# A change to a kernel

A Trainium2 kernel in raw Bass. Each change is traced through the code before it is run; then its result is given, and at the end why.

## The inputs

The reference program's inputs, by name, type and shape:

~~~text
x: float32 [32, 128, 128]
itok_B_0_2: int32 [32]
itok_B_0_7: int32 [32]
L0_cond_w1_nr: float32 [128, 128]
L0_cond_b1_nr: float32 [128]
L0_cond_w2_nr: float32 [128, 128]
L0_cond_b2_nr: float32 [128]
L0_cond_w1_tsr: float32 [128, 128]
L0_cond_b1_tsr: float32 [128]
L0_cond_w2_tsr: float32 [128, 128]
L0_cond_b2_tsr: float32 [128]
L0_cond_w1_sr: float32 [128, 256]
L0_cond_b1_sr: float32 [256]
L0_cond_w2_sr: float32 [256, 128]
L0_cond_b2_sr: float32 [128]
L0_cond_w3_sr: float32 [128, 128]
L0_cond_b3_sr: float32 [128]
L0_cond_gamma: float32 [128]
L0_cond_beta: float32 [128]
L1_cond_Wi: float32 [8, 128, 512]
L1_cond_bi: float32 [8, 512]
L1_cond_Wo: float32 [8, 512, 128]
L1_cond_bo: float32 [8, 128]
L1_cond_gamma: float32 [8, 128]
L1_cond_beta: float32 [8, 128]
~~~

## The kernel

This version passes the check below.

~~~python
from contextlib import ExitStack
import concourse.bass as bass
from concourse import mybir
P = 128
G = 4
ALU = mybir.AluOpType
ACT = mybir.ActivationFunctionType
F32 = mybir.dt.float32
I32 = mybir.dt.int32
EPS0 = 1e-5
EPS1 = 1e-12
def conditional_then_expert_layers(nc, x, indices, w0, rows0, cols0_dram, wi, wo, b_hid_dram, rows1, out):
    N, S, H = x.shape
    _, E, I = wi.shape
    NG = N // G
    KI = I // P
    BR = 4
    SR = 2
    LEAD = 3
    SLOTS = 8
    ALONE = N - G
    assert S == P and H == P and I == 4 * P and NG == 8
    assert w0.shape == (H, 9 * H) and rows0.shape == (5 * H,) and rows1.shape == (3 * E * H,)
    with ExitStack() as ctx:
        def sb(name, shape, dt=F32):
            return ctx.enter_context(nc.sbuf_tensor(name, shape, dt))
        def psum(name, shape):
            return ctx.enter_context(nc.psum_tensor(name, shape, F32))
        def sem(name):
            return ctx.enter_context(nc.semaphore(name))
        ident = sb("ident", [P, P])
        raw_idx = sb("raw_idx", [1, 2, N], I32)
        idx_tmp = sb("idx_tmp", [1, 2, N], I32)
        branch = sb("branch", [1, N], I32)
        expert_of = sb("expert_of", [1, N], I32)
        first_of = sb("first_of", [1, 3 * G], I32)
        tok = sb("tok", [P, N, H])
        n_tok = sb("n_tok", [P, 2, G, H])
        x1T = sb("x1T", [P, N, S])
        w_in = sb("w_in", [P, 4, H])
        w_first = sb("w_first", [P, 3, G, H])
        w_last = sb("w_last", [P, BR, H])
        w_mid = sb("w_mid", [P, 2, H])
        gb0_row = sb("gb0_row", [P, 2, H])
        cols0 = sb("cols0", [P, 7])
        SR_LO, SR_HI, MID, GAMMA, BETA = range(2, 7)
        b_fin = sb("b_fin", [P, BR])
        b_last = sb("b_last", [P, BR, H])
        w_hid = sb("w_hid", [P, SLOTS, I])
        wo_sb = sb("wo_sb", [P, E, KI, H])
        wo_early = sb("wo_early", [P, G, KI, H])
        b_hid = sb("b_hid", [P, E, KI])
        bo_row = sb("bo_row", [P, E, H])
        g1_row = sb("g1_row", [P, E, H])
        be1_row = sb("be1_row", [P, E, H])
        xT = sb("xT", [P, 2, G, S])
        h_lo = sb("h_lo", [P, 2, G, S])
        h_hi = sb("h_hi", [P, 2, G, S])
        h_fin = sb("h_fin", [P, 2, G, S])
        hidT = sb("hidT", [P, 2, KI, S])
        stats0 = sb("stats0", [P, G, 6])
        mv0 = sb("mv0", [P, 2, G, 2])
        var0 = sb("var0", [P, 2, G])
        rstd0 = sb("rstd0", [P, 2, G])
        stats1 = sb("stats1", [P, 2, 6])
        mv1 = sb("mv1", [P, 2, 2, 2])
        var1 = sb("var1", [P, 2, 2])
        rstd1 = sb("rstd1", [P, 2, 2])
        eps0 = sb("eps0", [P, G])
        eps1 = sb("eps1", [P, 2])
        gelu_fetched = sb("gelu_fetched", [P, 1])
        minus_half = sb("minus_half", [P, G])
        p_t = psum("p_t", [P, G, S])
        p_lo = psum("p_lo", [P, G, S])
        p_hi = psum("p_hi", [P, G, S])
        p_last = psum("p_last", [P, G, H])
        p_hid = [psum(f"p_hid{k}", [P, G, S]) for k in range(2)]
        p_out = [psum(f"p_out{k}", [P, G, H]) for k in range(2)]
        at_xT = [p_t, p_hid[0], p_t, p_out[1]] + [p_t] * (NG - 4)
        at_xT_0b = p_hid[1]
        at_lo = [p_lo, p_out[0]] + [p_lo] * (NG - 2)
        at_hi = [p_hi, p_out[1]] + [p_hi] * (NG - 2)
        at_last_0b = p_hid[1]
        at_end = [bank[:, 0, :] for bank in (p_out[0], p_lo, p_hi, p_last)]
        idx_loaded = sem("idx_loaded")
        x0_loaded = [sem(f"x0_loaded{k}") for k in range(2)]
        x_loaded = [None] + [sem(f"x_loaded{k}") for k in range(1, NG)]
        w_in_loaded = sem("w_in_loaded")
        w_hi_loaded = sem("w_hi_loaded")
        w_mid_loaded = sem("w_mid_loaded")
        w_last_loaded = sem("w_last_loaded")
        w_first_loaded = [sem(f"w_first_loaded{k}") for k in range(3)]
        w_hid_loaded = [sem(f"w_hid_loaded{k}") for k in range(SLOTS)]
        cols0_loaded = sem("cols0_loaded")
        b_last_loaded = sem("b_last_loaded")
        gb0_loaded = sem("gb0_loaded")
        b_hid_loaded = sem("b_hid_loaded")
        wo_loaded = sem("wo_loaded")
        wo_early_loaded = [sem(f"wo_early_loaded{k}") for k in range(G)]
        bo_loaded = sem("bo_loaded")
        rows_loaded = sem("rows_loaded")
        zeroed = sem("zeroed")
        ident_made = sem("ident_made")
        idx_step = sem("idx_step")
        idx_ready = sem("idx_ready")
        b_fin_ready = sem("b_fin_ready")
        w_first_copied = sem("w_first_copied")
        xT_done = sem("xT_done")
        xT_copied = sem("xT_copied")
        xT_copied_by_dve = sem("xT_copied_by_dve")
        first_done = sem("first_done")
        hi_done = sem("hi_done")
        lo_ready = sem("lo_ready")
        hi_ready = sem("hi_ready")
        mid_passed = sem("mid_passed")
        fin_ready = sem("fin_ready")
        last_done = sem("last_done")
        xb_ready = sem("xb_ready")
        y_ready = sem("y_ready")
        stats0_ready = sem("stats0_ready")
        mv0_ready = sem("mv0_ready")
        var0_ready = sem("var0_ready")
        rstd0_ready = sem("rstd0_ready")
        n_ready = sem("n_ready")
        residual_ready = sem("residual_ready")
        x1T_done = sem("x1T_done")
        x1T_copied = sem("x1T_copied")
        bo_ready = sem("bo_ready")
        biased = sem("biased")
        hid_done = sem("hid_done")
        hidT_ready = sem("hidT_ready")
        o_done = sem("o_done")
        r_ready = sem("r_ready")
        stats1_ready = sem("stats1_ready")
        mv1_ready = sem("mv1_ready")
        var1_ready = sem("var1_ready")
        var1_alone_ready = sem("var1_alone_ready")
        rstd1_ready = sem("rstd1_ready")
        centred = sem("centred")
        y1_ready = sem("y1_ready")
        scaled_by_act = sem("scaled_by_act")
        y1_by_pool = sem("y1_by_pool")
        stored = sem("stored")
        registers = {}
        def load_values(eng, name, src, first, count, top):
            for k in range(count):
                if f"{name}{k}" not in registers:
                    registers[f"{name}{k}"] = eng.alloc_register(f"{name}{k}")
            regs = [registers[f"{name}{k}"] for k in range(count)]
            eng.load(regs, src[0:1, first:first + count])
            return regs, [eng.snap(r, min_val=0, max_val=top) for r in regs]
        block = ctx.enter_context(nc.Block())
        def row(ap, first, n):
            return ap[first:first + n].rearrange("(a n) -> a n", a=1).broadcast_to([P, n])
        def flat(t):
            return t.rearrange("p a h -> p (a h)")
        def group(t, n):
            return t[:, n * G:(n + 1) * G, :]
        ZEROED = 6
        @block.sync
        def _(sp):
            def token_major(first, count):
                return x[first:first + count].rearrange("n s h -> s n h")
            def load_x(n):
                sp.dma_start(group(tok, n), token_major(n * G, G)).then_inc(x_loaded[n], 16)
            def load_w_first(n):
                _, br = load_values(sp, "sp_br", branch, n * G, G, BR - 1)
                if n >= 3:
                    sp.wait_ge(first_done, n - 2)
                for j in range(G):
                    sp.dma_start(w_first[:, n % 3, j, :], w0[:, bass.ds(br[j] * H, H)]).then_inc(w_first_loaded[n % 3], 16)
            def load_w_hid(first, count):
                _, ex = load_values(sp, "sp_ex", expert_of, first, count, E - 1)
                for j in range(count):
                    i = first + j
                    if i >= SLOTS:
                        sp.wait_ge(hid_done, i - SLOTS + 1)
                    sp.dma_start(w_hid[:, i % SLOTS, :], flat(wi[:, bass.ds(ex[j], 1), :])).then_inc(w_hid_loaded[i % SLOTS], 16)
                return ex
            def load_wo_early(first, ex):
                for j, e in enumerate(ex):
                    sp.dma_start(wo_early[:, first + j:first + j + 1], wo[:, bass.ds(e, 1)]).then_inc(wo_early_loaded[first + j], 16)
            def store(first, count, ready=None):
                sp.wait_ge(y1_ready, ready or first + count)
                sp.dma_start(out[first:first + count].rearrange("n s h -> s n h"), tok[:, first:first + count, :]).then_inc(stored, 16)
            for k in range(2):
                sp.dma_start(tok[:, 2 * k:2 * k + 2, :], token_major(2 * k, 2)).then_inc(x0_loaded[k], 16)
            load_x(1)
            sp.dma_start(flat(b_last[:, 0:3, :]), row(rows0, 0, 3 * H)).then_inc(b_last_loaded, 16)
            sp.dma_start(flat(w_mid[:]), w0[:, 7 * H:9 * H]).then_inc(w_mid_loaded, 16)
            load_x(2)
            sp.dma_start(flat(w_last[:, 0:3, :]), w0[:, 4 * H:7 * H]).then_inc(w_last_loaded, 16)
            sp.wait_ge(idx_ready, 1)
            ex = load_w_hid(0, 2)
            sp.dma_start(b_hid[:], b_hid_dram).then_inc(b_hid_loaded, 16)
            load_x(3)
            sp.dma_start(flat(gb0_row[:]), row(rows0, 3 * H, 2 * H)).then_inc(gb0_loaded, 16)
            sp.dma_start(flat(bo_row[:]), row(rows1, 0, E * H)).then_inc(bo_loaded, 16)
            load_wo_early(0, ex)
            ex = load_w_hid(2, 2)
            load_wo_early(2, ex)
            load_w_first(3)
            for k, t in enumerate((g1_row, be1_row)):
                sp.dma_start(flat(t[:]), row(rows1, (k + 1) * E * H, E * H)).then_inc(rows_loaded, 16)
            load_x(4)
            load_w_hid(4, 2)
            sp.dma_start(wo_sb[:], wo).then_inc(wo_loaded, 16)
            load_w_hid(6, 2)
            load_w_first(4)
            load_x(5)
            load_w_first(5)
            load_x(6)
            load_x(7)
            for g in range(NG):
                if g + 6 < NG:
                    load_w_first(g + 6)
                if g + 2 < NG:
                    load_w_hid((g + 2) * G, G)
                if 1 <= g < NG - 1:
                    store((g - 1) * G, G)
            store((NG - 2) * G, G)
            sp.wait_ge(y1_by_pool, 1)
            store(N - 4, 2, N - 3)
            store(N - 2, 1, N - 2)
            store(N - 1, 1, N - 1)
            sp.wait_ge(stored, 16 * (NG - 1 + 3))
        @block.gpsimd
        def _(pool):
            nc.gpsimd.memset(ident[:], 0.0).then_inc(zeroed, 1)
            pool.wait_ge(zeroed, 1)
            nc.gpsimd.affine_select(out=ident[:], in_=ident[:], compare_op=ALU.not_equal, fill=1.0, base=0,
                                    pattern=[[-1, P]], channel_multiplier=1).then_inc(ident_made, 1)
            nc.gpsimd.memset(eps0[:], EPS0).then_inc(zeroed, 1)
            nc.gpsimd.memset(b_last[:, 3, :], 0.0).then_inc(zeroed, 1)
            nc.gpsimd.memset(w_last[:, 3, :], 0.0).then_inc(zeroed, 1)
            nc.gpsimd.memset(minus_half[:], -0.5).then_inc(zeroed, 1)
            nc.gpsimd.memset(eps1[:], EPS1).then_inc(zeroed, 1)
            pool.wait_ge(zeroed, ZEROED)
            def add_last_bias(n):
                _, br = load_values(pool, "pool_br", branch, n * G, G, BR - 1)
                pool.wait_ge(xT_done, 2 * n + 2)
                for j in range(G):
                    at = tok[:, n * G + j:n * G + j + 1, :]
                    nc.gpsimd.tensor_tensor(out=at, in0=at, in1=b_last[:, bass.ds(br[j], 1), :], op=ALU.add).then_inc(xb_ready, 1)
            def invert_deviation0(n):
                par = n % 2
                pool.wait_ge(mv0_ready, n * G + G)
                nc.gpsimd.tensor_tensor(out=var0[:, par, :], in0=mv0[:, par, :, 1], in1=eps0[:], op=ALU.add).then_inc(var0_ready, 2)
                pool.wait_ge(var0_ready, 2 * n + 2)
                nc.gpsimd.tensor_tensor(out=rstd0[:, par, :], in0=var0[:, par, :], in1=minus_half[:], op=ALU.pow).then_inc(rstd0_ready, 2)
            def invert_deviation0_of_pair(p):
                js = slice(2 * p, 2 * p + 2)
                pool.wait_ge(mv0_ready, 2 * p + 2)
                nc.gpsimd.tensor_tensor(out=var0[:, 0, js], in0=mv0[:, 0, js, 1], in1=eps0[:, js], op=ALU.add).then_inc(var0_ready, 1)
                pool.wait_ge(var0_ready, p + 1)
                nc.gpsimd.tensor_tensor(out=rstd0[:, 0, js], in0=var0[:, 0, js], in1=minus_half[:, js], op=ALU.pow).then_inc(rstd0_ready, 1)
            def residual(n):
                pool.wait_ge(n_ready, n * G + G)
                nc.gpsimd.tensor_tensor(out=group(tok, n), in0=n_tok[:, n % 2],
                                        in1=gb0_row[:, 0:1, :].broadcast_to([P, G, H]), op=ALU.mult).then_inc(residual_ready, 1)
            def add_bo(n):
                _, ex = load_values(pool, "pool_ex", expert_of, n * G, G, E - 1)
                pool.wait_ge(residual_ready, n + 1)
                for j in range(G):
                    at = tok[:, n * G + j:n * G + j + 1, :]
                    nc.gpsimd.tensor_tensor(out=at, in0=at, in1=bo_row[:, bass.ds(ex[j], 1), :], op=ALU.add).then_inc(biased, 1)
            def invert_deviation1(u):
                par = u % 2
                if u > 1:
                    pool.wait_ge(y1_ready, 2 * u - 2)
                pool.wait_ge(mv1_ready, 2 * u + 2)
                nc.gpsimd.tensor_tensor(out=var1[:, par, :], in0=mv1[:, par, :, 1], in1=eps1[:], op=ALU.add).then_inc(var1_ready, 2)
                pool.wait_ge(var1_ready, 2 * u + 2)
                nc.gpsimd.tensor_tensor(out=rstd1[:, par, :], in0=var1[:, par, :], in1=minus_half[:, 0:2], op=ALU.pow).then_inc(rstd1_ready, 2)
            def invert_deviation1_alone(i):
                j = i % 2
                par = i // 2 % 2
                if j == 0:
                    pool.wait_ge(y1_ready, i - 2)
                pool.wait_ge(var1_alone_ready, i - ALONE + 1)
                nc.gpsimd.tensor_tensor(out=rstd1[:, par, j:j + 1], in0=var1[:, par, j:j + 1], in1=minus_half[:, 0:1], op=ALU.pow).then_inc(rstd1_ready, 1)
            pool.wait_ge(idx_ready, 1)
            pool.wait_ge(b_last_loaded, 16)
            add_last_bias(0)
            add_last_bias(1)
            add_last_bias(2)
            invert_deviation0_of_pair(0)
            invert_deviation0_of_pair(1)
            pool.wait_ge(gb0_loaded, 16)
            residual(0)
            invert_deviation0(1)
            pool.wait_ge(bo_ready, 1)
            add_bo(0)
            add_last_bias(3)
            residual(1)
            invert_deviation1(0)
            invert_deviation0(2)
            add_bo(1)
            residual(2)
            for g in range(NG - 1):
                n = g + LEAD
                if n + 1 < NG:
                    add_last_bias(n + 1)
                if n < NG:
                    invert_deviation0(n)
                invert_deviation1(2 * g + 1)
                if n - 1 < NG:
                    add_bo(n - 1)
                if n < NG:
                    residual(n)
                if g < NG - 2:
                    invert_deviation1(2 * g + 2)
            invert_deviation1_alone(ALONE)
            invert_deviation1_alone(ALONE + 1)
            _, ex = load_values(pool, "pool_ex", expert_of, ALONE, G, E - 1)
            at = tok[:, ALONE + 1:ALONE + 2, :]
            pool.wait_ge(scaled_by_act, 1)
            nc.gpsimd.tensor_tensor(out=at, in0=at, in1=be1_row[:, bass.ds(ex[1], 1), :], op=ALU.add).then_inc(y1_by_pool, 1)
            invert_deviation1_alone(N - 2)
            invert_deviation1_alone(N - 1)
        @block.tensor
        def _(pe):
            def transpose_x0(p):
                pe.wait_ge(x0_loaded[p], 16)
                for j in (2 * p, 2 * p + 1):
                    mm = nc.tensor.transpose((at_xT_0b if p else at_xT[0])[:, j, :], tok[:, j, :], ident[:])
                mm.then_inc(xT_done, 1)
            def transpose_x(n, seqs=range(G), after_mid=False):
                if seqs[0] == 0:
                    pe.wait_ge(x_loaded[n], 16)
                for j in seqs:
                    mm = nc.tensor.transpose(at_xT[n][:, j, :], tok[:, n * G + j, :], ident[:])
                    if after_mid and j == seqs[0]:
                        mm.then_inc(mid_passed, 1)
                if seqs[-1] == G - 1:
                    mm.then_inc(xT_done, 2)
            def first_product(n):
                if n in (2, 3):
                    pe.wait_ge(xT_copied_by_dve, n - 1)
                elif n > 0:
                    pe.wait_ge(xT_copied, 4 if n == 1 else 2 * n - 2)
                if n >= 3:
                    pe.wait_ge(w_first_loaded[n % 3], 16 * G * (n // 3))
                for j in range(G):
                    if n == 0 and j % 2 == 0:
                        pe.wait_ge(xT_copied, j // 2 + 1)
                    if n < 3:
                        pe.wait_ge(w_first_copied, n * G + j + 1)
                    mm = nc.tensor.matmul(at_lo[n][:, j, :], w_first[:, n % 3, j, :], xT[:, n % 2, j, :], start=True, stop=True)
                mm.then_inc(first_done, 1)
            def high_product(n):
                if n == 0:
                    pe.wait_ge(w_hi_loaded, 16)
                if n >= 2:
                    pe.wait_ge(hi_ready, n if n > 2 else 1)
                nc.tensor.matmul(flat(at_hi[n][:]), w_in[:, 3, :], flat(xT[:, n % 2]), start=True, stop=True).then_inc(hi_done, 1)
            def load_tile_experts(g):
                return load_values(pe, f"pe_ex{g % 2}_", expert_of, g * G, G, E - 1)[1]
            def load_branches(n):
                return load_values(pe, f"pe_br{n % 3}_", branch, n * G, G, BR - 1)
            def mid_product(n, c):
                pe.wait_ge(lo_ready, n + 1)
                pe.wait_ge(hi_ready, n + 1)
                for j in range(G):
                    with pe.If_eq(c[j], SR):
                        nc.tensor.matmul(at_lo[n][:, j, :], w_mid[:, 0, :], h_lo[:, n % 2, j, :], start=True, stop=False)
                        nc.tensor.matmul(at_lo[n][:, j, :], w_mid[:, 1, :], h_hi[:, n % 2, j, :], start=False, stop=True)
            def high_and_middle_around(n, j, c, between):
                at = at_lo[n][:, j, :]
                done = 4 + G * (n - 4) + j
                with pe.If_eq(c[j], SR):
                    pe.wait_ge(hi_ready, done)
                    nc.tensor.matmul(p_hi[:, j, :], w_in[:, 3, :], xT[:, n % 2, j, :], start=True, stop=True).then_inc(hi_done, 1)
                    between(False)
                    pe.wait_ge(lo_ready, n + 1)
                    pe.wait_ge(hi_ready, done + 1)
                    nc.tensor.matmul(at, w_mid[:, 0, :], h_lo[:, n % 2, j, :], start=True, stop=False)
                    nc.tensor.matmul(at, w_mid[:, 1, :], h_hi[:, n % 2, j, :], start=False, stop=True)
                with pe.Else():
                    between(True)
            def last_product(n, br):
                if n == 1:
                    pe.wait_ge(y_ready, 1)
                elif n >= 2:
                    pe.wait_ge(y_ready, 2 * n)
                for j in range(G):
                    pe.wait_ge(fin_ready, n * G + j + 1)
                    mm = nc.tensor.matmul((at_last_0b if n == 0 and j >= 2 else p_last)[:, j, :], h_fin[:, n % 2, j, :],
                                          flat(w_last[:, bass.ds(br[j], 1), :]), start=True, stop=True)
                    if n == 0 and j % 2 == 1:
                        mm.then_inc(last_done, 1)
                if n > 0:
                    mm.then_inc(last_done, 2)
            def transpose_n0(p):
                pe.wait_ge(n_ready, 2 * p + 2)
                for j in (2 * p, 2 * p + 1):
                    mm = nc.tensor.transpose(p_t[:, j, :], n_tok[:, 0, j, :], ident[:])
                mm.then_inc(x1T_done, 1)
            def transpose_n(n):
                pe.wait_ge(n_ready, n * G + G)
                for j in range(G):
                    mm = nc.tensor.transpose(p_t[:, j, :], n_tok[:, n % 2, j, :], ident[:])
                mm.then_inc(x1T_done, 2)
            def hidden(i, after_mid=False, for_hi=False):
                pe.wait_ge(w_hid_loaded[i % SLOTS], 16 * (i // SLOTS) + 16)
                pe.wait_ge(x1T_copied, 1 if i < 2 else 2 * (i // G) + 2)
                if i == 1:
                    pe.wait_ge(y_ready, 2)
                if i >= 2:
                    pe.wait_ge(hidT_ready, KI * (i - 1))
                for k in range(KI):
                    mm = nc.tensor.matmul(p_hid[i % 2][:, k, :], w_hid[:, i % SLOTS, k * P:(k + 1) * P], x1T[:, i, :],
                                          start=True, stop=True)
                    if k == 0 and after_mid:
                        mm.then_inc(mid_passed, 1)
                    if k == 0 and for_hi:
                        mm.then_inc(hi_done, 1)
                mm.then_inc(hid_done, 1)
            def output(i, e, after_mid=False, for_hi=False):
                out_at = at_end[i - ALONE] if i >= ALONE else p_out[i // 2 % 2][:, i % 2, :]
                if i < G:
                    pe.wait_ge(wo_early_loaded[i], 16)
                elif i == G:
                    pe.wait_ge(wo_loaded, 16)
                if i % 2 == 0 and i >= 4:
                    pe.wait_ge(r_ready, i // 2 - 1)
                if i == N - 1:
                    pe.wait_ge(biased, N)
                    nc.tensor.matmul(out_at, ident[:], tok[:, i, :], start=True, stop=False)
                for k in range(KI):
                    if k % 2 == 0:
                        pe.wait_ge(hidT_ready, KI * i + k + 2)
                    second = wo_early[:, i, k, :] if i < G else flat(wo_sb[:, bass.ds(e, 1), k, :])
                    mm = nc.tensor.matmul(out_at, hidT[:, i % 2, k, :], second, start=(k == 0 and i < N - 1), stop=(k == KI - 1))
                    if k == 0 and after_mid:
                        mm.then_inc(mid_passed, 1)
                    if k == 0 and for_hi:
                        mm.then_inc(hi_done, 1)
                mm.then_inc(o_done, 1)
            def keep_warm(count):
                for _ in range(count):
                    nc.tensor.transpose(p_last[:, 0, :], ident[:], ident[:])
            pe.wait_ge(ident_made, 1)
            keep_warm(12)
            transpose_x0(0)
            pe.wait_ge(idx_ready, 1)
            c0, br0 = load_branches(0)
            transpose_x0(1)
            c1, br1 = load_branches(1)
            transpose_x(1)
            pe.wait_ge(w_in_loaded, 16)
            first_product(0)
            high_product(0)
            first_product(1)
            transpose_x(2, range(0, 2))
            pe.wait_ge(w_mid_loaded, 16)
            mid_product(0, c0)
            transpose_x(2, range(2, 4), after_mid=True)
            high_product(1)
            pe.wait_ge(w_last_loaded, 16)
            pe.wait_ge(zeroed, ZEROED)
            last_product(0, br0)
            first_product(2)
            c2, br2 = load_branches(2)
            high_product(2)
            mid_product(1, c1)
            transpose_x(3, after_mid=True)
            transpose_n0(0)
            last_product(1, br1)
            hidden(0)
            transpose_n0(1)
            hidden(1)
            mid_product(2, c2)
            output(0, None, after_mid=True)
            c3, br3 = load_branches(3)
            hidden(2)
            output(1, None)
            last_product(2, br2)
            hidden(3)
            transpose_n(1)
            first_product(3)
            high_product(3)
            output(2, None)
            pe.wait_ge(x1T_copied, 4)
            transpose_x(4)
            mid_product(3, c3)
            hidden(4, after_mid=True)
            output(3, None)
            next_ex = load_tile_experts(1)
            next_branches = load_branches(4)
            last_product(3, br3)
            pe.wait_ge(xT_copied, 6)
            transpose_n(2)
            for g in range(1, NG):
                n = g + LEAD
                i = g * G
                ex, (c, br) = next_ex, next_branches
                if n < NG:
                    first_product(n)
                    hidden(i + 1)
                    high_and_middle_around(n, 0, c, lambda alone: output(i, ex[0], for_hi=alone))
                    high_and_middle_around(n, 1, c, lambda alone: hidden(i + 2, for_hi=alone))
                    if n + 1 < NG:
                        pe.wait_ge(x1T_copied, 2 * n - 2)
                        transpose_x(n + 1)
                    high_and_middle_around(n, 2, c, lambda alone: output(i + 1, ex[1], for_hi=alone))
                    if n + 1 < NG:
                        pe.wait_ge(xT_copied, 2 * n)
                    else:
                        pe.wait_ge(x1T_copied, 2 * n - 2)
                    transpose_n(n - 1)
                    high_and_middle_around(n, 3, c, lambda alone: hidden(i + 3, for_hi=alone))
                    output(i + 2, ex[2], after_mid=True)
                    hidden(i + G)
                    next_ex = load_tile_experts(g + 1)
                    if n + 1 < NG:
                        next_branches = load_branches(n + 1)
                    last_product(n, br)
                else:
                    hidden(i + 1)
                    output(i, ex[0])
                    hidden(i + 2)
                    output(i + 1, ex[1])
                    if n == NG + 1:
                        pe.wait_ge(x1T_copied, 2 * NG - 2)
                        transpose_n(NG - 1)
                    hidden(i + 3)
                    output(i + 2, ex[2])
                    if i + G < N:
                        hidden(i + G)
                        next_ex = load_tile_experts(g + 1)
                output(i + 3, ex[3])
        @block.scalar
        def _(act):
            act.dma_start(flat(raw_idx[:]), indices.rearrange("(a b) n -> a (b n)", a=1)).then_inc(idx_loaded, 16)
            act.dma_start(flat(w_in[:, 0:3, :]), w0[:, 0:3 * H]).then_inc(w_in_loaded, 16)
            act.dma_start(w_in[:, 3, :], w0[:, 3 * H:4 * H]).then_inc(w_hi_loaded, 16)
            act.dma_start(cols0[:], cols0_dram).then_inc(cols0_loaded, 16)
            act.wait_ge(zeroed, 2)
            nc.scalar.activation(gelu_fetched[:], eps0[:, 0:1], ACT.Gelu)
            def copy_xT0(p):
                act.wait_ge(xT_done, p + 1)
                js = slice(2 * p, 2 * p + 2)
                nc.scalar.copy(xT[:, 0, js], (at_xT_0b if p else at_xT[0])[:, js]).then_inc(xT_copied, 1)
            def copy_xT(n):
                act.wait_ge(xT_done, 2 * n + 2)
                nc.scalar.copy(xT[:, n % 2], at_xT[n][:]).then_inc(xT_copied, 2)
            def gelu_lo(n):
                act.wait_ge(first_done, n + 1)
                nc.scalar.activation(h_lo[:, n % 2], at_lo[n][:], ACT.Gelu, bias=cols0[:, SR_LO:SR_LO + 1]).then_inc(lo_ready, 1)
            def gelu_hi(n):
                act.wait_ge(hi_done, n + 1)
                nc.scalar.activation(h_hi[:, n % 2], at_hi[n][:], ACT.Gelu, bias=cols0[:, SR_HI:SR_HI + 1]).then_inc(hi_ready, 1)
            def gelu_hi_of(n, j):
                act.wait_ge(hi_done, 4 + G * (n - 4) + j + 1)
                nc.scalar.activation(h_hi[:, n % 2, j, :], p_hi[:, j, :], ACT.Gelu, bias=cols0[:, SR_HI:SR_HI + 1]).then_inc(hi_ready, 1)
            def gelu_fin(n):
                _, br = load_values(act, "act_br", branch, n * G, G, BR - 1)
                act.wait_ge(mid_passed, n + 1)
                if n >= 2:
                    act.wait_ge(last_done, 2 * n - 2)
                for j in range(G):
                    nc.scalar.activation(h_fin[:, n % 2, j, :], at_lo[n][:, j, :], ACT.Gelu,
                                         bias=b_fin[:, bass.ds(br[j], 1)]).then_inc(fin_ready, 1)
            def copy_x1T0(p):
                act.wait_ge(x1T_done, p + 1)
                js = slice(2 * p, 2 * p + 2)
                nc.scalar.activation(x1T[:, js, :], p_t[:, js, :], ACT.Identity, bias=cols0[:, BETA:BETA + 1],
                                     scale=cols0[:, GAMMA:GAMMA + 1]).then_inc(x1T_copied, 1)
            def copy_x1T(n):
                act.wait_ge(x1T_done, 2 * n + 2)
                nc.scalar.activation(group(x1T, n), p_t[:], ACT.Identity, bias=cols0[:, BETA:BETA + 1],
                                     scale=cols0[:, GAMMA:GAMMA + 1]).then_inc(x1T_copied, 2)
            def gelu_hidden(i, e):
                act.wait_ge(hid_done, i + 1)
                for k in range(KI):
                    nc.scalar.activation(hidT[:, i % 2, k, :], p_hid[i % 2][:, k, :], ACT.Gelu,
                                         bias=b_hid[:, bass.ds(e, 1), k]).then_inc(hidT_ready, 1)
            copy_xT0(0)
            copy_xT0(1)
            copy_xT(1)
            act.wait_ge(cols0_loaded, 16)
            gelu_lo(0)
            gelu_hi(0)
            act.wait_ge(idx_ready, 1)
            act.wait_ge(b_fin_ready, 2)
            gelu_fin(0)
            gelu_lo(1)
            gelu_hi(1)
            gelu_lo(2)
            gelu_hi(2)
            gelu_fin(1)
            copy_x1T0(0)
            act.wait_ge(b_hid_loaded, 16)
            _, ex = load_values(act, "act_ex", expert_of, 0, G, E - 1)
            gelu_hidden(0, ex[0])
            copy_x1T0(1)
            gelu_hidden(1, ex[1])
            gelu_fin(2)
            gelu_hidden(2, ex[2])
            copy_x1T(1)
            gelu_lo(3)
            gelu_hi(3)
            gelu_hidden(3, ex[3])
            copy_xT(4)
            _, ex = load_values(act, "act_ex", expert_of, G, G, E - 1)
            gelu_fin(3)
            gelu_hidden(4, ex[0])
            copy_x1T(2)
            for g in range(1, NG):
                n = g + LEAD
                i = g * G
                if n < NG:
                    gelu_lo(n)
                    gelu_hi_of(n, 0)
                    gelu_hidden(i + 1, ex[1])
                    gelu_hi_of(n, 1)
                    if n + 1 < NG:
                        copy_xT(n + 1)
                    gelu_hi_of(n, 2)
                    gelu_hidden(i + 2, ex[2])
                    gelu_hi_of(n, 3)
                    copy_x1T(n - 1)
                    gelu_fin(n)
                    gelu_hidden(i + 3, ex[3])
                else:
                    gelu_hidden(i + 1, ex[1])
                    gelu_hidden(i + 2, ex[2])
                    if n == NG + 1:
                        copy_x1T(NG - 1)
                    gelu_hidden(i + 3, ex[3])
                if i + G < N:
                    _, ex = load_values(act, "act_ex", expert_of, i + G, G, E - 1)
                    gelu_hidden(i + G, ex[0])
            act.wait_ge(rstd1_ready, ALONE + 2)
            act.wait_ge(centred, ALONE + 2)
            nc.scalar.activation(tok[:, ALONE + 1, :], tok[:, ALONE + 1, :], ACT.Identity, scale=rstd1[:, 0, 1:2]).then_inc(scaled_by_act, 1)
        @block.vector
        def _(dve):
            dve.wait_ge(idx_loaded, 16)
            nc.vector.tensor_scalar(idx_tmp[:, 0, :], raw_idx[:, 0, :], 0, 8, ALU.is_lt, ALU.mult).then_inc(idx_step, 1)
            nc.vector.tensor_scalar(idx_tmp[:, 1, :], raw_idx[:, 1, :], 0, E, ALU.is_lt, ALU.mult).then_inc(idx_step, 1)
            dve.wait_ge(idx_step, 2)
            nc.vector.tensor_tensor(branch[:], raw_idx[:, 0, :], idx_tmp[:, 0, :], ALU.max).then_inc(idx_step, 1)
            nc.vector.tensor_tensor(expert_of[:], raw_idx[:, 1, :], idx_tmp[:, 1, :], ALU.add).then_inc(idx_step, 1)
            dve.wait_ge(idx_step, 4)
            nc.vector.tensor_scalar(branch[:], branch[:], 3, None, ALU.min).then_inc(idx_step, 1)
            nc.vector.tensor_scalar(expert_of[:], expert_of[:], 0, E - 1, ALU.max, ALU.min).then_inc(idx_step, 1)
            dve.wait_ge(idx_step, 6)
            nc.vector.nop().then_inc(idx_ready, 1)
            nc.vector.tensor_scalar(first_of[:], branch[:, 0:3 * G], SR, None, ALU.min).then_inc(idx_step, 1)
            dve.wait_ge(idx_step, 7)
            def copy_w_first(n):
                _, br = load_values(dve, "dve_br", first_of, n * G, G, SR)
                for j in range(G):
                    nc.vector.tensor_copy(w_first[:, n, j:j + 1, :], w_in[:, bass.ds(br[j], 1), :]).then_inc(w_first_copied, 1)
            def copy_xT(n):
                dve.wait_ge(xT_done, 2 * n + 2)
                dve.wait_ge(hi_done, n - 1)
                nc.vector.tensor_copy(xT[:, n % 2], at_xT[n][:]).then_inc(xT_copied_by_dve, 1)
            def add_branch0(p):
                js = slice(2 * p, 2 * p + 2)
                dve.wait_ge(last_done, p + 1)
                dve.wait_ge(xb_ready, 2 * p + 2)
                nc.vector.tensor_tensor(tok[:, js, :], (at_last_0b if p else p_last)[:, js, :], tok[:, js, :], ALU.add).then_inc(y_ready, 1)
            def measure0(p):
                dve.wait_ge(y_ready, p + 1)
                for j in (2 * p, 2 * p + 1):
                    nc.vector.bn_stats(stats0[:, j, :], tok[:, j, :]).then_inc(stats0_ready, 1)
                dve.wait_ge(stats0_ready, 2 * p + 2)
                for j in (2 * p, 2 * p + 1):
                    nc.vector.bn_aggr(mv0[:, 0, j, :], stats0[:, j, :]).then_inc(mv0_ready, 1)
            def norm0_of_pair(p):
                dve.wait_ge(rstd0_ready, p + 1)
                for j in (2 * p, 2 * p + 1):
                    nc.vector.tensor_scalar(n_tok[:, 0, j, :], tok[:, j, :], mv0[:, 0, j, 0:1], rstd0[:, 0, j:j + 1],
                                            ALU.subtract, ALU.mult).then_inc(n_ready, 1)
            def add_branch(n):
                dve.wait_ge(last_done, 2 * n + 2)
                dve.wait_ge(xb_ready, n * G + G)
                nc.vector.tensor_tensor(group(tok, n), p_last[:], group(tok, n), ALU.add).then_inc(y_ready, 2)
            def take_stats0(n):
                dve.wait_ge(y_ready, 2 * n + 2)
                for j in range(G):
                    nc.vector.bn_stats(stats0[:, j, :], tok[:, n * G + j, :]).then_inc(stats0_ready, 1)
            def gather_stats0(n):
                dve.wait_ge(stats0_ready, n * G + G)
                for j in range(G):
                    nc.vector.bn_aggr(mv0[:, n % 2, j, :], stats0[:, j, :]).then_inc(mv0_ready, 1)
            def norm0(n):
                par = n % 2
                if n >= 2:
                    dve.wait_ge(x1T_done, 2 * n - 2)
                    dve.wait_ge(residual_ready, n - 1)
                dve.wait_ge(rstd0_ready, 2 * n + 2)
                for j in range(G):
                    nc.vector.tensor_scalar(n_tok[:, par, j, :], tok[:, n * G + j, :], mv0[:, par, j, 0:1], rstd0[:, par, j:j + 1],
                                            ALU.subtract, ALU.mult).then_inc(n_ready, 1)
            def add_expert(u):
                pair = tok[:, 2 * u:2 * u + 2, :]
                dve.wait_ge(o_done, 2 * u + 2)
                dve.wait_ge(biased, 2 * u + 2)
                nc.vector.tensor_tensor(pair, p_out[u % 2][:, 0:2, :], pair, ALU.add).then_inc(r_ready, 1)
            def take_stats1(u):
                dve.wait_ge(r_ready, u + 1)
                for j in range(2):
                    nc.vector.bn_stats(stats1[:, j, :], tok[:, 2 * u + j, :]).then_inc(stats1_ready, 1)
            def gather_stats1(u):
                dve.wait_ge(stats1_ready, 2 * u + 2)
                for j in range(2):
                    nc.vector.bn_aggr(mv1[:, u % 2, j, :], stats1[:, j, :]).then_inc(mv1_ready, 1)
            def centre(i, e, source=None):
                at = tok[:, i:i + 1, :]
                nc.vector.scalar_tensor_tensor(out=at, in0=at if source is None else source, scalar=mv1[:, i // 2 % 2, i % 2, 0:1], in1=g1_row[:, bass.ds(e, 1), :],
                                               op0=ALU.subtract, op1=ALU.mult).then_inc(centred, 1)
            def scale(i, e):
                at = tok[:, i:i + 1, :]
                dve.wait_ge(rstd1_ready, i + 1)
                dve.wait_ge(centred, i + 1)
                nc.vector.scalar_tensor_tensor(out=at, in0=at, scalar=rstd1[:, i // 2 % 2, i % 2:i % 2 + 1],
                                               in1=be1_row[:, bass.ds(e, 1), :], op0=ALU.mult, op1=ALU.add).then_inc(y1_ready, 1)
            def load_experts(g):
                return load_values(dve, f"dve_ex{g % 3}_", expert_of, g * G, G, E - 1)[1]
            def finish_pair(u, ex):
                dve.wait_ge(mv1_ready, 2 * u + 2)
                for j in range(2):
                    centre(2 * u + j, ex[2 * u % G + j])
                for j in range(2):
                    scale(2 * u + j, ex[2 * u % G + j])
            dve.wait_ge(w_in_loaded, 16)
            copy_w_first(0)
            copy_w_first(1)
            dve.wait_ge(cols0_loaded, 16)
            nc.vector.tensor_copy(b_fin[:, 0:2], cols0[:, 0:2]).then_inc(b_fin_ready, 1)
            nc.vector.tensor_copy(b_fin[:, 2:4], cols0[:, MID:MID + 2]).then_inc(b_fin_ready, 1)
            copy_w_first(2)
            copy_xT(2)
            add_branch0(0)
            measure0(0)
            add_branch0(1)
            measure0(1)
            norm0_of_pair(0)
            norm0_of_pair(1)
            add_branch(1)
            take_stats0(1)
            gather_stats0(1)
            copy_xT(3)
            dve.wait_ge(gb0_loaded, 16)
            dve.wait_ge(bo_loaded, 16)
            nc.vector.tensor_tensor(bo_row[:], bo_row[:], gb0_row[:, 1:2, :].broadcast_to([P, E, H]), ALU.add).then_inc(bo_ready, 1)
            norm0(1)
            add_expert(0)
            take_stats1(0)
            gather_stats1(0)
            add_branch(2)
            take_stats0(2)
            gather_stats0(2)
            ex = load_experts(0)
            dve.wait_ge(rows_loaded, 32)
            norm0(2)
            for g in range(NG - 2):
                n = g + LEAD
                ex_next = load_experts(g + 1)
                if n < NG:
                    add_branch(n)
                    take_stats0(n)
                add_expert(2 * g + 1)
                if n < NG:
                    gather_stats0(n)
                take_stats1(2 * g + 1)
                gather_stats1(2 * g + 1)
                finish_pair(2 * g, ex)
                if n < NG:
                    norm0(n)
                if g == NG - 3:
                    ex_end = load_experts(NG - 1)
                add_expert(2 * g + 2)
                take_stats1(2 * g + 2)
                gather_stats1(2 * g + 2)
                finish_pair(2 * g + 1, ex)
                ex = ex_next
            def add_expert_alone(i):
                dve.wait_ge(o_done, i + 1)
                dve.wait_ge(biased, i + 1)
                nc.vector.tensor_tensor(tok[:, i, :], at_end[i - ALONE], tok[:, i, :], ALU.add).then_inc(r_ready, 1)
                dve.wait_ge(r_ready, ALONE // 2 + i - ALONE + 1)
            def measure1_alone(i, at):
                par, j = i // 2 % 2, i % 2
                nc.vector.bn_stats(stats1[:, j, :], at).then_inc(stats1_ready, 1)
                dve.wait_ge(stats1_ready, i + 1)
                nc.vector.bn_aggr(mv1[:, par, j, :], stats1[:, j, :]).then_inc(mv1_ready, 1)
                dve.wait_ge(mv1_ready, i + 1)
                nc.vector.tensor_scalar(var1[:, par, j:j + 1], mv1[:, par, j, 1:2], EPS1, None, ALU.add).then_inc(var1_alone_ready, 1)
            finish_pair(ALONE // 2 - 2, ex)
            add_expert(ALONE // 2 - 1)
            take_stats1(ALONE // 2 - 1)
            gather_stats1(ALONE // 2 - 1)
            dve.wait_ge(mv1_ready, ALONE)
            for j in range(2):
                centre(ALONE - 2 + j, ex[2 + j])
            add_expert_alone(ALONE)
            measure1_alone(ALONE, tok[:, ALONE, :])
            for j in range(2):
                scale(ALONE - 2 + j, ex[2 + j])
            add_expert_alone(ALONE + 1)
            measure1_alone(ALONE + 1, tok[:, ALONE + 1, :])
            centre(ALONE, ex_end[0])
            scale(ALONE, ex_end[0])
            centre(ALONE + 1, ex_end[1])
            add_expert_alone(N - 2)
            measure1_alone(N - 2, tok[:, N - 2, :])
            centre(N - 2, ex_end[2])
            dve.wait_ge(o_done, N)
            measure1_alone(N - 1, at_end[3])
            centre(N - 1, ex_end[3], p_last[:, 0:1, :])
            scale(N - 2, ex_end[2])
            scale(N - 1, ex_end[3])
def kernel(**inputs):
    import numpy as _np
    import concourse.bacc as _bacc
    from concourse import mybir as _mybir
    from concourse.bass_utils import run_bass_kernel_spmd as _run
    a0 = {k[len("L0_cond_"):]: _np.asarray(v) for k, v in inputs.items() if k.startswith("L0_cond_")}
    a1 = {k[len("L1_cond_"):]: _np.asarray(v) for k, v in inputs.items() if k.startswith("L1_cond_")}
    h = a0["w1_nr"].shape[0]
    laid_out = {
        "x": _np.asarray(inputs["x"]),
        "indices": _np.stack([_np.asarray(inputs["itok_B_0_2"]), _np.asarray(inputs["itok_B_0_7"])]),
        "w0": _np.concatenate([a0["w1_nr"], a0["w1_tsr"], a0["w1_sr"], a0["w2_nr"], a0["w2_tsr"], a0["w3_sr"],
                               a0["w2_sr"][:h], a0["w2_sr"][h:]], axis=1),
        "rows0": _np.concatenate([a0["b2_nr"], a0["b2_tsr"], a0["b3_sr"], a0["gamma"], a0["beta"]]),
        "cols0": _np.stack([a0["b1_nr"], a0["b1_tsr"], a0["b1_sr"][:h], a0["b1_sr"][h:], a0["b2_sr"],
                            a0["gamma"], a0["beta"]], axis=1),
        "wi": a1["Wi"].transpose(1, 0, 2),
        "wo": a1["Wo"].reshape(a1["Wo"].shape[0], -1, h, h).transpose(2, 0, 1, 3),
        "b_hid": a1["bi"].reshape(-1, a1["bi"].shape[1] // h, h).transpose(2, 0, 1),
        "rows1": _np.concatenate([a1["bo"].ravel(), a1["gamma"].ravel(), a1["beta"].ravel()]),
    }
    nc = _bacc.Bacc("TRN2", target_bir_lowering=False, num_devices=1)
    arrays, args = {}, []
    for name, a in laid_out.items():
        a = _np.ascontiguousarray(a)
        arrays[f"in_{name}_dram"] = a
        args.append(nc.dram_tensor(f"in_{name}_dram", a.shape, _mybir.dt.from_np(a.dtype), kind="ExternalInput").ap())
    args.append(nc.dram_tensor("out_0_dram", laid_out["x"].shape, _mybir.dt.float32, kind="ExternalOutput").ap())
    conditional_then_expert_layers(nc, *args)
    r = _run(nc, [arrays], core_ids=[0])
    return r.results[0]["out_0_dram"]
~~~

## The check

Each version is built for the chip and then run in the instruction-level simulator with its race detector on. The run must end, and the outputs must be finite and agree with the reference within bounds. A version can fail by a data race, a semaphore race, a deadlock, NaN or inf, wrong values, a read of memory that it has not written, or a refusal by the build. The simulator fills memory that was never written with NaN and refuses most reads of bytes that still belong to an earlier tile. The race detector takes semaphore waits and drains, with what follows from them, as order. Queue order serves between TensorE's matmuls and transposes, except in the row-tile case below; on another engine it does not order a compute instruction's write after an earlier compute instruction's read, whatever the distance. It also counts as data races, when nothing orders them, two engines on one PSUM bank and 32-partition quadrant, reads included; two matmuls from different row tiles of one tiling mode into one bank and quadrant; and two Pool instructions in which different Q7 cores both read or both write the same 16 partitions, the cores being counted from each operand's start partition. A wait on an engine's compute instruction covers its earlier compute instructions. Most reads of SBUF or PSUM bytes last written under another tensor's name are refused, padding included.

## Change 1, to the kernel above

~~~diff
--- before.py
+++ after.py
@@ -29,6 +29,7 @@
         def sem(name):
             return ctx.enter_context(nc.semaphore(name))
         ident = sb("ident", [P, P])
+        nought = sb("nought", [P, P])
         raw_idx = sb("raw_idx", [1, 2, N], I32)
         idx_tmp = sb("idx_tmp", [1, 2, N], I32)
         branch = sb("branch", [1, N], I32)
@@ -101,6 +102,7 @@
         rows_loaded = sem("rows_loaded")
         zeroed = sem("zeroed")
         ident_made = sem("ident_made")
+        nought_made = sem("nought_made")
         idx_step = sem("idx_step")
         idx_ready = sem("idx_ready")
         b_fin_ready = sem("b_fin_ready")
@@ -194,9 +196,9 @@
             ex = load_w_hid(0, 2)
             sp.dma_start(b_hid[:], b_hid_dram).then_inc(b_hid_loaded, 16)
             load_x(3)
+            load_wo_early(0, ex)
             sp.dma_start(flat(gb0_row[:]), row(rows0, 3 * H, 2 * H)).then_inc(gb0_loaded, 16)
             sp.dma_start(flat(bo_row[:]), row(rows1, 0, E * H)).then_inc(bo_loaded, 16)
-            load_wo_early(0, ex)
             ex = load_w_hid(2, 2)
             load_wo_early(2, ex)
             load_w_first(3)
@@ -204,9 +206,9 @@
                 sp.dma_start(flat(t[:]), row(rows1, (k + 1) * E * H, E * H)).then_inc(rows_loaded, 16)
             load_x(4)
             load_w_hid(4, 2)
+            load_w_first(4)
             sp.dma_start(wo_sb[:], wo).then_inc(wo_loaded, 16)
             load_w_hid(6, 2)
-            load_w_first(4)
             load_x(5)
             load_w_first(5)
             load_x(6)
@@ -283,9 +285,9 @@
             pool.wait_ge(b_last_loaded, 16)
             add_last_bias(0)
             add_last_bias(1)
-            add_last_bias(2)
             invert_deviation0_of_pair(0)
             invert_deviation0_of_pair(1)
+            add_last_bias(2)
             pool.wait_ge(gb0_loaded, 16)
             residual(0)
             invert_deviation0(1)
@@ -334,11 +336,11 @@
                         mm.then_inc(mid_passed, 1)
                 if seqs[-1] == G - 1:
                     mm.then_inc(xT_done, 2)
-            def first_product(n):
-                if n in (2, 3):
-                    pe.wait_ge(xT_copied_by_dve, n - 1)
+            def first_product(n, after_mid=False):
+                if n in (1, 2, 3):
+                    pe.wait_ge(xT_copied_by_dve, n)
                 elif n > 0:
-                    pe.wait_ge(xT_copied, 4 if n == 1 else 2 * n - 2)
+                    pe.wait_ge(xT_copied, 2 * n - 4)
                 if n >= 3:
                     pe.wait_ge(w_first_loaded[n % 3], 16 * G * (n // 3))
                 for j in range(G):
@@ -347,13 +349,19 @@
                     if n < 3:
                         pe.wait_ge(w_first_copied, n * G + j + 1)
                     mm = nc.tensor.matmul(at_lo[n][:, j, :], w_first[:, n % 3, j, :], xT[:, n % 2, j, :], start=True, stop=True)
+                    if after_mid and j == 0:
+                        mm.then_inc(mid_passed, 1)
                 mm.then_inc(first_done, 1)
-            def high_product(n):
+            def high_product(n, after_mid=False):
                 if n == 0:
                     pe.wait_ge(w_hi_loaded, 16)
                 if n >= 2:
                     pe.wait_ge(hi_ready, n if n > 2 else 1)
-                nc.tensor.matmul(flat(at_hi[n][:]), w_in[:, 3, :], flat(xT[:, n % 2]), start=True, stop=True).then_inc(hi_done, 1)
+                seqs = slice(0, G)
+                if after_mid:
+                    nc.tensor.matmul(at_hi[n][:, 0, :], w_in[:, 3, :], xT[:, n % 2, 0, :], start=True, stop=True).then_inc(mid_passed, 1)
+                    seqs = slice(1, G)
+                nc.tensor.matmul(flat(at_hi[n][:, seqs]), w_in[:, 3, :], flat(xT[:, n % 2, seqs]), start=True, stop=True).then_inc(hi_done, 1)
             def load_tile_experts(g):
                 return load_values(pe, f"pe_ex{g % 2}_", expert_of, g * G, G, E - 1)[1]
             def load_branches(n):
@@ -439,41 +447,43 @@
                 mm.then_inc(o_done, 1)
             def keep_warm(count):
                 for _ in range(count):
-                    nc.tensor.transpose(p_last[:, 0, :], ident[:], ident[:])
+                    nc.tensor.matmul(p_last[:, 0, :], nought[:], nought[:], start=True, stop=True)
+            pe.wait_ge(nought_made, 1)
+            keep_warm(6)
             pe.wait_ge(ident_made, 1)
-            keep_warm(12)
-            transpose_x0(0)
             pe.wait_ge(idx_ready, 1)
             c0, br0 = load_branches(0)
+            transpose_x0(0)
+            keep_warm(1)
             transpose_x0(1)
+            keep_warm(1)
             c1, br1 = load_branches(1)
-            transpose_x(1)
             pe.wait_ge(w_in_loaded, 16)
             first_product(0)
             high_product(0)
-            first_product(1)
-            transpose_x(2, range(0, 2))
+            transpose_x(1)
             pe.wait_ge(w_mid_loaded, 16)
             mid_product(0, c0)
-            transpose_x(2, range(2, 4), after_mid=True)
-            high_product(1)
+            first_product(1, after_mid=True)
+            transpose_x(2)
             pe.wait_ge(w_last_loaded, 16)
             pe.wait_ge(zeroed, ZEROED)
             last_product(0, br0)
+            high_product(1)
             first_product(2)
-            c2, br2 = load_branches(2)
-            high_product(2)
             mid_product(1, c1)
-            transpose_x(3, after_mid=True)
+            high_product(2, after_mid=True)
             transpose_n0(0)
             last_product(1, br1)
+            c2, br2 = load_branches(2)
+            transpose_n0(1)
             hidden(0)
-            transpose_n0(1)
             hidden(1)
+            transpose_x(3)
+            output(0, None)
             mid_product(2, c2)
-            output(0, None, after_mid=True)
             c3, br3 = load_branches(3)
-            hidden(2)
+            hidden(2, after_mid=True)
             output(1, None)
             last_product(2, br2)
             hidden(3)
@@ -489,7 +499,7 @@
             next_ex = load_tile_experts(1)
             next_branches = load_branches(4)
             last_product(3, br3)
-            pe.wait_ge(xT_copied, 6)
+            pe.wait_ge(xT_copied, 4)
             transpose_n(2)
             for g in range(1, NG):
                 n = g + LEAD
@@ -505,7 +515,7 @@
                         transpose_x(n + 1)
                     high_and_middle_around(n, 2, c, lambda alone: output(i + 1, ex[1], for_hi=alone))
                     if n + 1 < NG:
-                        pe.wait_ge(xT_copied, 2 * n)
+                        pe.wait_ge(xT_copied, 2 * n - 2)
                     else:
                         pe.wait_ge(x1T_copied, 2 * n - 2)
                     transpose_n(n - 1)
@@ -578,7 +588,6 @@
                                          bias=b_hid[:, bass.ds(e, 1), k]).then_inc(hidT_ready, 1)
             copy_xT0(0)
             copy_xT0(1)
-            copy_xT(1)
             act.wait_ge(cols0_loaded, 16)
             gelu_lo(0)
             gelu_hi(0)
@@ -587,14 +596,14 @@
             gelu_fin(0)
             gelu_lo(1)
             gelu_hi(1)
-            gelu_lo(2)
-            gelu_hi(2)
             gelu_fin(1)
             copy_x1T0(0)
+            gelu_lo(2)
+            copy_x1T0(1)
             act.wait_ge(b_hid_loaded, 16)
             _, ex = load_values(act, "act_ex", expert_of, 0, G, E - 1)
             gelu_hidden(0, ex[0])
-            copy_x1T0(1)
+            gelu_hi(2)
             gelu_hidden(1, ex[1])
             gelu_fin(2)
             gelu_hidden(2, ex[2])
@@ -637,6 +646,7 @@
             nc.scalar.activation(tok[:, ALONE + 1, :], tok[:, ALONE + 1, :], ACT.Identity, scale=rstd1[:, 0, 1:2]).then_inc(scaled_by_act, 1)
         @block.vector
         def _(dve):
+            nc.vector.memset(nought[:], 0.0).then_inc(nought_made, 1)
             dve.wait_ge(idx_loaded, 16)
             nc.vector.tensor_scalar(idx_tmp[:, 0, :], raw_idx[:, 0, :], 0, 8, ALU.is_lt, ALU.mult).then_inc(idx_step, 1)
             nc.vector.tensor_scalar(idx_tmp[:, 1, :], raw_idx[:, 1, :], 0, E, ALU.is_lt, ALU.mult).then_inc(idx_step, 1)
@@ -656,7 +666,8 @@
                     nc.vector.tensor_copy(w_first[:, n, j:j + 1, :], w_in[:, bass.ds(br[j], 1), :]).then_inc(w_first_copied, 1)
             def copy_xT(n):
                 dve.wait_ge(xT_done, 2 * n + 2)
-                dve.wait_ge(hi_done, n - 1)
+                if n > 1:
+                    dve.wait_ge(hi_done, n - 1)
                 nc.vector.tensor_copy(xT[:, n % 2], at_xT[n][:]).then_inc(xT_copied_by_dve, 1)
             def add_branch0(p):
                 js = slice(2 * p, 2 * p + 2)
@@ -734,6 +745,7 @@
             nc.vector.tensor_copy(b_fin[:, 0:2], cols0[:, 0:2]).then_inc(b_fin_ready, 1)
             nc.vector.tensor_copy(b_fin[:, 2:4], cols0[:, MID:MID + 2]).then_inc(b_fin_ready, 1)
             copy_w_first(2)
+            copy_xT(1)
             copy_xT(2)
             add_branch0(0)
             measure0(0)
~~~

### Trace

1. The hunks, in order.
- New SBUF tensor `nought` [128,128] fp32 (512 B per partition) and new semaphore `nought_made`.
- Sync: `load_wo_early(0, ex)` moves before the `gb0_row` and `bo_row` loads; `load_w_first(4)` moves before `wo_sb`.
- Pool: `add_last_bias(2)` moves after the two pair inversions.
- PE helpers: `first_product` waits on `xT_copied_by_dve` for n = 1, 2, 3 and on `xT_copied` 2n-4 later, and gains `after_mid`; `high_product` gains `after_mid`, which splits its matmul.
- PE prologue: `keep_warm` multiplies `nought` into `p_last`. The transposes, products, `transpose_n0(1)`, `hidden(0)`, `transpose_x(3)` and `output(0)` change order.
- PE waits on `xT_copied` become 4 and 2n-2.
- ACT: `copy_xT(1)` leaves; `gelu_lo(2)`, `gelu_hi(2)` and `copy_x1T0(1)` move.
- DVE: memset of `nought`; `copy_xT(1)` is added before `copy_xT(2)`, with the `hi_done` wait only for n > 1.

2. `nought`: who writes it before it is read? DVE runs `memset(nought[:], 0.0).then_inc(nought_made, 1)` first, and PE runs `wait_ge(nought_made, 1)` before `keep_warm(6)`. The operands are SBUF fp32 and the output is 128 fp32 columns of `p_last`. No other engine reads `p_last` until `add_branch0(0)`, which waits for `last_done` 1, later on PE. Closed.

3. Sync moves. `ex` from `load_w_hid(0, 2)` is still held when `load_wo_early(0, ex)` runs, since no `sp_ex` load lies between. `load_w_first(4)` waits for `first_done` 2, given by `first_product(1)`, which needs nothing loaded after that point. Its slot w_first[:,1] was last read by that same product. No deadlock here.

4. Pool move. The pair inversions wait for `mv0_ready` 2 and 4. DVE reaches them after `add_branch0(1)`, which needs `xb_ready` 4 and `last_done` 2. `add_last_bias(0)` gives `xb_ready` 4 with `xT_done` 2. `add_last_bias(1)` needs `xT_done` 4, given by `transpose_x(1)`. `add_last_bias(2)` is first needed by `add_branch(2)` (`xb_ready` 12). No cycle.

5. xT counts. `xT_done` runs 1, 2, 4, 6, 8. DVE's `copy_xT(1)` waits for 4, `copy_xT(2)` for 6 and `hi_done` 1, `copy_xT(3)` for 8 and `hi_done` 2. The last overwrites xT[:,1] after `high_product(1)` and the earlier `first_product(1)` have read it. `xT_copied` is now 2 after `copy_xT0`, 4 after `copy_xT(4)`, 6 after `copy_xT(5)`. `first_product(4)` waits for 2*4-4 = 4 and `first_product(7)` for 10, which is 2+2*4. The in-loop wait for the copy of n+1 is 2n-2: n = 4 gives 6, right. Closed.

6. `mid_passed`. Increments: `first_product(1)` at j = 0 follows `mid_product(0)`; the first matmul of `high_product(2)` follows `mid_product(1)`; `hidden(2, after_mid=True)` follows `mid_product(2)`; `hidden(4)` follows `mid_product(3)`. `gelu_fin(n)` waits for n+1. Each signalling matmul is issued after the conditional ones, and the Trainium skill's TensorE page says matmuls complete in program order. Does `gelu_fin(0)` wait in a circle? It needs `copy_xT(1)` on DVE, which needs `cols0_loaded` and `xT_done` 4, nothing from ACT. Closed.

7. The split `high_product(2)`. Column block 0 goes to p_hi with start, then blocks 1 to 3 with start, N = 384. The second start clears bits and not data, and nothing accumulates. `hi_done` sits on the second matmul, so count 3 covers both. p_hi was read by `gelu_hi(0)`, covered by the `hi_ready` wait. Closed.

8. Banks before the `n0` transposes.
- `transpose_x(1)` writes p_hid[0], fresh.
- `transpose_x(2)` writes p_t, whose reader `copy_xT0(0)` is covered by the `xT_copied` waits in `first_product(0)`.
- `last_product(0)` writes p_last and p_hid[1]; the latter's reader `copy_xT0(1)` is covered by `xT_copied` 2.
- `first_product(2)` writes p_lo after `fin_ready` 4.
- `transpose_n0(0)` writes p_t after `xT_copied_by_dve` 2, waited for in `first_product(2)`, which covers DVE's `copy_xT(2)`.

9. `transpose_n0(1)` now comes directly after `last_product(1)` and the branch register loads. Does anything order it after ACT's read of the same bank by `copy_x1T0(0)`? That read is `nc.scalar.activation(x1T[:, js, :], p_t[:, js, :], ...)` with js = 0:2. It follows `act.wait_ge(x1T_done, 1)` and increments `x1T_copied`. `transpose_n0(1)` writes `p_t[:, 2:4]`: other columns, but the same bank and all four quadrants.

PE's waits between the two transposes are:
- in `last_product(1)`: `y_ready` 1 and `fin_ready` 5 to 8;
- in `transpose_n0(1)`: `n_ready` 4.

`fin_ready` 8 is the last increment of `gelu_fin(1)`, and ACT issues `gelu_fin(1)` and then `copy_x1T0(0)`. So the wait covers ACT only up to the instruction before the copy. `y_ready` 1 comes from `add_branch0(0)`. `n_ready` 4 comes from `norm0_of_pair(1)`, which waits for `rstd0_ready` 2, in turn from Pool after `mv0_ready` 4. None of that chain waits for `x1T_copied`.

10. Where was the order earlier? The old sequence was `transpose_n0(0)`, `last_product(1)`, `hidden(0)`, `transpose_n0(1)`, and `hidden(0)` runs `pe.wait_ge(x1T_copied, 1 if i < 2 ...)`. That wait covered the ACT read. Now `hidden(0)` follows `transpose_n0(1)`, so the first `x1T_copied` wait comes after the write.

The ACT copy depends only on `x1T_done` 1 from `transpose_n0(0)`, so the other direction is not ordered either. Both become ready around `fin_ready` 8, so overlap is likely too. The Trainium skill's PSUM page says a TensorE write against a ScalarE read in one bank and quadrant collides even at disjoint columns, and the check counts the pair as a race.

11. The rest, briefly.
- `hidden(0)` writes p_hid[0] after DVE's `copy_xT(1)`, covered by `xT_copied_by_dve` 1.
- `hidden(1)` writes p_hid[1] after `y_ready` 2.
- `transpose_x(3)` writes p_out[1]; `gelu_hi(1)` is covered by `hi_ready` 2 in `mid_product(1)`.
- `output(0)` writes p_out[0] after `fin_ready` 8.
- `output(2)` writes p_out[1] after `first_product(3)` waited for `xT_copied_by_dve` 3.
- `gelu_hidden(2)` rewrites hidT[:,0] after `hid_done` 3, which follows `output(0)`.
- ACT's `gelu_hi(2)` before `gelu_hidden(1)` needs only `hi_done` 3, already given. No cycle.

12. Weighing: one fault is found, an unordered PE write and ACT read of bank p_t between `transpose_n0(1)` and `copy_x1T0(0)`. The missing order does not depend on data or branches. Nothing else reached earlier fails, and counts and values otherwise hold. The forecast is a data race through a PSUM bank conflict.

Verdict before the run: it fails with a data race (chance of passing: 4 in 100).

### Result

The version failed with a data race.

~~~text
PsumBankConflict: PSUM bank conflict (core 0): PE WRITE(p_t) and the earlier Activation READ(p_t) both use PSUM bank 0, partitions 0-31, and nothing orders them: the earlier instruction is Activation instruction #20 and engine PE is only synchronized with Activation instructions through #19.
Prior Instruction I-3607 : ACT Activation wait:S[x1T_done]>=1 out=[dt.float32@x1T_set:[[4096, 128], [1, 256]]] in=[dt.float32@p_t_set:[[512, 128], [1, 256]], dt.float32@cols0_set+6:[[7, 128], [1, 1]], dt.float32@cols0_set+5:[[7, 128], [1, 1]], 0] func=ActivationFunctionType.Identity  update:S[x1T_copied]++1
Current Instruction I-1492 :  PE Matmult wait:S[n_ready]>=4 out=[dt.float32@p_t_set+256:[[512, 128], [1, 128]]] in=[dt.float32@ident_set:[[128, 128], [1, 128]], dt.float32@n_tok_set+256:[[1024, 128], [1, 128]]] start_tensor_calc=True stop_tensor_calc=True is_transpose=True tile_size=(128, 128) tile_position=(0, 0) 
~~~

## Trying a fix

Step 9 found this fault. `I-1492` is the first matmul of `transpose_n0(1)`, at `p_t_set+256`; `I-3607` is `copy_x1T0(0)`, Activation #20. PE's `fin_ready` wait reaches only #19. A wait for `x1T_copied` 1 before the write supplies the order and keeps the new sequence.

~~~diff
--- before.py
+++ after.py
@@ -402,4 +402,6 @@
             def transpose_n0(p):
                 pe.wait_ge(n_ready, 2 * p + 2)
+                if p == 1:
+                    pe.wait_ge(x1T_copied, 1)
                 for j in (2 * p, 2 * p + 1):
                     mm = nc.tensor.transpose(p_t[:, j, :], n_tok[:, 0, j, :], ident[:])
~~~

The first increment of `x1T_copied` comes from `copy_x1T0(0)`, so both matmuls of `transpose_n0(1)` follow its read of `p_t`. That copy needs `x1T_done` 1, already issued, and `gelu_fin(1)`, whose results `last_product(1)` has already awaited, so no circle forms. The later write by `transpose_n(1)` follows the `x1T_copied` 2 wait in `hidden(2)`. The remaining risk is a second fault in the reordered prologue; none was found in the recounted banks and counts. Chance of passing: 92 in 100.

The patched version passed the check.

The run confirms that the added wait closes the reported pair and that no second fault lay behind it in this check; the patched version was not run on a chip. The patch cures the fault. It keeps the new call order, and adds one wait, which holds PE at `transpose_n0(1)` until `copy_x1T0(0)` has completed. The bank rule forbids the overlap of these two.

## Why change 1 failed

The deciding rule is bank and quadrant, not address; both the check and the Trainium skill's PSUM page give it. That page measures a TensorE write against a ScalarE read in one bank and quadrant as `PSUM_COLLISION`, disjoint columns included. Before the change, the wait inside `hidden(0)` protected these lines. A chip would be harmed whenever the two overlap; how often they do was not measured.

The trace in hindsight. Step 9 decided it, and step 10 named the lost wait in `hidden(0)`. Two side statements are false.

Step 4, on `mv0_ready` 2 and 4: "DVE reaches them after `add_branch0(1)`". Count 2 comes from `measure0(0)`, which runs before `add_branch0(1)`; only count 4 comes after.

Step 6, on `copy_xT(1)`: "nothing from ACT". Its `xT_done` 4 comes from `transpose_x(1)`, behind `first_product(0)`, which waits for `xT_copied` 1 and 2 from ACT. Those copies precede `gelu_fin(0)`, so there is still no circle.

Step 10's "overlap is likely too" is a guess about timing; the message shows only missing order. The pass of the patched version settles, for this check, the counts and orders that it shares with the failing one.

To carry over. When calls on one engine are reordered, list the semaphore waits inside each moved call and check whether an access that now precedes one relied on it for its order against a conflicting access of another engine. In PSUM, any two accesses by different engines to one bank and quadrant conflict, reads and other columns included.
